# A change to a kernel

A Trainium2 kernel in raw Bass. Each change is traced through the code before it is run; then its result is given, and at the end why.

## The kernel

This version passes the check below. Parts that the changes do not touch are left out, as marked.

~~~python
import concourse.bass as bass
from concourse import mybir
from contextlib import ExitStack
fp32 = mybir.dt.float32
f32r = mybir.dt.float32r
bf16 = mybir.dt.bfloat16
i32 = mybir.dt.int32
u32 = mybir.dt.uint32
ALU = mybir.AluOpType
ACT = mybir.ActivationFunctionType
AX = mybir.AxisListType
P = 128
GR = 4
NT = GR * P
LAYERS = 3
QUAD = 4
UNITS = QUAD * LAYERS
def build(nc, x, adj, W, w_ih, w_hh, b_ih, b_hh, W1, b1, Wg, bg, Wd, bd, out):
    GRAPHS = x.shape[0]
    GROUPS = GRAPHS // GR
    QUADS = GROUPS // QUAD
    TOK = GRAPHS * P
    HID = W1.shape[1]
    KC = HID // P
    CT = P // KC
    E = Wd.shape[0]
    EPS = 1e-5
    REGION = TOK + P
    ROW = P + 4
    MEAN, RSTD, PROB, TOKEN = P, P + 1, P + 2, P + 3
    SLOTS = (TOK + E * (P - 1)) // P
    SGROUPS = -(-SLOTS // GR)
    FINE = SGROUPS - 3
    RING = 6
    NOBODY = 1 << 20
    EARLY = 8
    ACT_ROWS = 3
    EARLY_SG = (EARLY * GR - E + 1) // GR
    EARLY_SLOTS = EARLY_SG * GR
    LATE_SLOTS = SLOTS - EARLY_SLOTS
    h_out = out.rearrange("a n c -> (a n) c")
    sorted_rows = nc.dram_tensor("sorted_rows", ((E + 1) * REGION, ROW), fp32).ap()
    ctx = ExitStack()
    with ctx:
        def sb(name, shape, dt=fp32):
            return ctx.enter_context(nc.sbuf_tensor(name, shape, dt))
        def sem(name):
            return ctx.enter_context(nc.semaphore(name))
        ident = sb("ident", [P, P])
        half = sb("half", [P, QUAD * GR])
        before = sb("before", [P, P], bf16)
        ones = sb("ones", [P, P], bf16)
        blank, wake = sb("blank", [P, NT], bf16), sb("wake", [P, 1])
        wraw = sb("wraw", [P, 9, P])
        wT = sb("wT", [P, 6, P])
        whh_hi, whh_lo = sb("whh_hi", [P, 3 * P], f32r), sb("whh_lo", [P, 3 * P], f32r)
        wf_hi, wf_lo = sb("wf_hi", [P, LAYERS, 3 * P], f32r), sb("wf_lo", [P, LAYERS, 3 * P], f32r)
        w1raw = sb("w1raw", [P, HID])
        w1_hi, w1_lo = sb("w1_hi", [P, HID], f32r), sb("w1_lo", [P, HID], f32r)
        b1c = sb("b1c", [P, KC])
        wg_sb = sb("wg_sb", [P, KC, CT])
        wd_sb = sb("wd_sb", [P, E * KC * P])
        bd_bc = sb("bd_bc", [P, E * P])
        bg_bc = sb("bg_bc", [P, E])
        bi, bh = sb("bi", [P, 3]), sb("bh", [P, 3])
        bsum = sb("bsum", [P, 3])
        xrow = sb("xrow", [P, GRAPHS, ROW])
        xres = xrow[:, :, 0:P]
        adj_i = sb("adj_i", [P, GRAPHS, P], i32)
        A = sb("A", [P, QUAD, NT], f32r)
        hT = sb("hT", [P, QUAD, NT])
        hT_hi, hT_lo = sb("hT_hi", [P, QUAD, NT], f32r), sb("hT_lo", [P, QUAD, NT], f32r)
        hn_hi, hn_lo = sb("hn_hi", [P, 2, NT], f32r), sb("hn_lo", [P, 2, NT], f32r)
        ag_hi, ag_lo = sb("ag_hi", [P, 2, NT], f32r), sb("ag_lo", [P, 2, NT], f32r)
        r_sb, cand = sb("r_sb", [P, 2, NT]), sb("cand", [P, 2, NT])
        n_sb, diff = sb("n_sb", [P, 2, NT]), sb("diff", [P, 2, NT])
        z_sb = sb("z_sb", [P, QUAD, NT])
        xn = sb("xn", [P, QUAD, NT])
        stats = sb("stats", [P, QUAD, GR, 6])
        mv = sb("mv", [P, QUAD, GR, 2])
        shift_by = sb("shift_by", [P, QUAD, GR])
        ids = sb("ids", [P, GRAPHS], i32)
        lgT = sb("lgT", [P, 2, GR, CT])
        lg4 = sb("lg4", [P, 2, GR, E])
        sh, mt = (sb(n, [P, 2, GR, E]) for n in ("sh", "mt"))
        oh = sb("oh", [P, 2, GR + 1, E], bf16)
        th, num, den, ex, rk = (sb(n, [P, 2, GR, E]) for n in ("th", "num", "den", "ex", "rk"))
        gshift = sb("gshift", [P, GRAPHS])
        gstats = sb("gstats", [P, 2, GR, 6])
        mx, mv8, ssum, posf = (sb(n, [P, 2, GR]) for n in ("mx", "mv8", "ssum", "posf"))
        pos = sb("pos", [P, GROUPS, GR], u32)
        rev = sb("rev", [P, GR, E])
        ecap = sb("ecap", [P, E])
        base = sb("base", [P, E])
        iot = sb("iot", [P, GR * E], i32)
        ecap_i = sb("ecap_i", [P, E], i32)
        tri_i = sb("tri_i", [P, E, E], i32)
        tri = sb("tri", [P, E, E])
        slot_i, slot = sb("slot_i", [P, 1], i32), sb("slot", [P, 1])
        nf, nblk, cum, skip, le = (sb(n, [P, E]) for n in ("nf", "nblk", "cum", "skip", "le"))
        ni = sb("ni", [P, E], i32)
        cumt = sb("cumt", [P, E, E])
        esum, rsum = sb("esum", [P, 1]), sb("rsum", [P, 1])
        used = sb("used", [P, E + 1])
        room, shift = sb("room", [P, E]), sb("shift", [P, E])
        first_used = sb("first_used", [P, 1])
        tab = sb("tab", [P, 3])
        tables = sb("tables", [1, 3, P], i32)
        row_tab, wd_tab, bd_tab = (tables[:, k, :] for k in range(3))
        pad_tab = sb("pad_tab", [1, E], i32)
        padrow = sb("padrow", [P, ROW])
        adj_f = adj_i[:, :, :].rearrange("p g n -> p (g n)").bitcast(fp32)
        HT = adj_f[:, 0:2 * KC * NT].rearrange("p (b k n) -> p b k n", b=2, k=KC)
        rows = adj_f[:, 2 * KC * NT:2 * KC * NT + RING * GR * ROW].rearrange(
            "p (b s r) -> p b s r", b=RING, s=GR)
        home = sb("home", [P, SGROUPS, GR], u32)
        yb = r_sb[:, :, :].rearrange("p b (s c) -> p b s c", s=GR)
        yo = cand[:, :, :].rearrange("p b (s c) -> p b s c", s=GR)
        bank = [ctx.enter_context(nc.psum_tensor(f"bank{i}", [P, NT], fp32)) for i in range(8)]
        pR, pZ, pGH, pGI, pAG, pT, pF, pX = bank
        WF = (pGI, pF, pX)
        LG = (pX, pAG)
        TAB = pF[0:1, P:4 * P]
        hh_in, ih_in, wl_in = sem("hh_in"), sem("ih_in"), sem("wl_in")
        ffn_in = sem("ffn_in")
        padded = sem("padded")
        b_in = sem("b_in")
        x_in, adj_in = [sem("x_in"), sem("x_in_odd")], [sem("adj_in"), sem("adj_in_odd")]
        passed = sem("passed")
        blank_ok = sem("blank_ok")
        c_id, c_msk, c_gp, c_dv = sem("c_id"), sem("c_msk"), sem("c_gp"), sem("c_dv")
        hh_tr, ih_tr, wl_tr, wt_sb, wf_ps = (sem(n) for n in ("hh_tr", "ih_tr", "wl_tr", "wt_sb", "wf_ps"))
        whi_done, wlo_done = sem("whi_done"), sem("wlo_done")
        w1_hi_done, w1_lo_done = sem("w1_hi_done"), sem("w1_lo_done")
        hh_ps, r_ps, z_ps, in_ps, ag_ps, t_ps, f_ps = (
            sem(n) for n in ("hh_ps", "r_ps", "z_ps", "in_ps", "ag_ps", "t_ps", "f_ps"))
        aghi_ok, r_ok, z_ok, n_ok, hnhi_ok, hthi_ok, h0_ok, h0hi_ok, x0hi_ok = (
            sem(n) for n in ("aghi_ok", "r_ok", "z_ok", "n_ok", "hnhi_ok", "hthi_ok", "h0_ok", "h0hi_ok", "x0hi_ok"))
        aglo_ok, h_ok, hnlo_ok, h0lo_ok, rhn_ok, cand_ok, x1_ok, adj_ok = (
            sem(n) for n in ("aglo_ok", "h_ok", "hnlo_ok", "h0lo_ok", "rhn_ok", "cand_ok", "x1_ok", "adj_ok"))
        bn_ok, mv_ok, var_ok, rstd_ok, xn_ok, shift_ok = (
            sem(n) for n in ("bn_ok", "mv_ok", "var_ok", "rstd_ok", "xn_ok", "shift_ok"))
        diff_ok, zd_ok, htlo_ok, x0lo_ok, x0lo_first = (
            sem(n) for n in ("diff_ok", "zd_ok", "htlo_ok", "x0lo_ok", "x0lo_first"))
        g_bn, g_mv, g_rstd, g_xn, g_t, g_xhi, g_xlo, g_w1, g_h, g_lg, g_lgT = (
            sem("g_" + n) for n in ("bn", "mv", "rstd", "xn", "t", "xhi", "xlo", "w1", "h", "lg", "lgT"))
        g_dve, g_sh, g_oh, g_th, g_rk, g_prob, g_pos, g_out, g_pdve, g_place, g_base = (
            sem("g_" + n) for n in ("dve", "sh", "oh", "th", "rk", "prob", "pos", "out", "pdve", "place", "base"))
        g_xn_act, g_shift = sem("g_xn_act"), sem("g_shift")
        g_tok, g_nw, g_lg4 = sem("g_tok"), sem("g_nw"), sem("g_lg4")
        g_early, g_late = g_out, sem("g_out_late")
        tb, t_ch, tab_ps, tab_ok, pad_ok = sem("tb"), sem("t_ch"), sem("tab_ps"), sem("tab_ok"), sem("pad_ok")
        t_made, t_ends, t_zero, t_used, t_late = (sem("t_" + n) for n in ("made", "ends", "zero", "used", "late"))
        e_in, e_xn, e_t, e_xhi, e_xlo, e_w1, e_h, e_y, e_yb, e_yo, e_out = (
            sem("e_" + n) for n in ("in", "xn", "t", "xhi", "xlo", "w1", "h", "y", "yb", "yo", "out"))
        e_home = sem("e_home")
        e_out = [e_out, sem("e_out_odd")]
        e_in = [e_in] + [sem(f"e_in{n}") for n in range(1, RING)]
        def hold(eng, s, value):
            if not isinstance(value, int) or value > 0:
                eng.wait_ge(s, value)
        def places(engine, row, sg, top):
            _, found = nc.values_load_multi_w_load_instructions(row[0:1, sg * GR:sg * GR + slots(sg)], engines=(engine,),
                                                                min_val=0, max_val=top)
            return found
        def settle(eng):
            eng.sem_inc(passed, 1)
        UN = UNITS * QUADS
        KINDS = {"all": (0, 1, 2), "first": (0,), "later": (1, 2), "inner": (0, 1), "last": (2,)}
        def layer(u):
            return (u % UNITS) // QUAD
        def exists(u):
            return 0 <= u < UN
        def first(u):
            return exists(u) and layer(u) == 0
        def made(kind, u):
            return sum(1 for v in range(u + 1) if layer(v) in KINDS[kind])
        def group(u):
            return (u // UNITS) * QUAD + u % QUAD
        def graph0(u):
            return group(u) * GR
        def ahead(s):
            return (3, 3, 2, 1, 3) if s < 3 else (9, 8, 5, 2, 2)
        STATS, SCALE, NORMAL, SPLIT, EDGES = range(5)
        EARLY_STATS = GROUPS - QUAD
        GATE_STATS = 3 + UNITS
        def before_gate(g):
            return GATE_STATS + (g // QUAD) * UNITS + (g % QUAD) * 2
        FIRST_STEPS = 3
        RETIRE = (6, 12)
        DVE_LOW = (0, 2)
        ACT_UNITS = 2
        FFN_WEIGHTS = UN - 9
        GATE_ROWS = UN - 7
        def landed(n, ways):
            return (n // ways + 1) * (GR * 16)
        def inside(s, n):
            return 0 <= s < n
        FFN_LOADS = 16 * 6
        def slots(sg):
            return min(GR, SLOTS - sg * GR)
        def cols(sg):
            return slots(sg) * P
        def sent(half):
            return sum(slots(sg) for sg in range(SGROUPS) if sg % 2 == half)
        block = ctx.enter_context(nc.Block())
        @block.sync
        def _(sp):
            xv = x.rearrange("g n c -> n g c")
            av = adj.rearrange("g s t -> s g t")
            def load_x(g):
                sp.dma_start(xres[:, g * GR:(g + 1) * GR, :], xv[:, g * GR:(g + 1) * GR, :]).then_inc(x_in[g % 2], 16)
            def load_adj(g):
                sp.dma_start(adj_i[:, g * GR:(g + 1) * GR, :], av[:, g * GR:(g + 1) * GR, :]).then_inc(adj_in[g % 2], 16)
            load_x(0)
# ... lines 216 to 233 left out
            def load_rows(sg):
                start = places(mybir.EngineType.SP, row_tab, sg, E * REGION)
                if sg >= RING:
                    sp.wait_ge(e_yo, (sg - RING + 1) * GR)
                for j in range(slots(sg)):
                    sp.dma_start(rows[:, sg % RING, j, :], sorted_rows[bass.ds(start[j], P), :]).then_inc(
                        e_in[sg % RING], 16)
            sp.wait_ge(tab_ok, 1)
            sp.wait_ge(g_early, EARLY * GR * 16)
            for sg in range(RING):
                load_rows(sg)
# ... lines 245 to 248 left out
            for sg in range(RING, EARLY_SG):
                load_rows(sg)
            sp.wait_ge(tab_ok, 2)
            sp.wait_ge(g_late, (GROUPS - EARLY) * GR * 16)
            sp.wait_ge(pad_ok, (E + 1) * 16)
            for sg in range(EARLY_SG, SGROUPS):
# ... lines 255 to 258 left out
        def _(pool):
# ... lines 260 to 279 left out
            def first_rows_low(u):
                hold(pool, x0hi_ok, made("first", u))
                nc.gpsimd.tensor_tensor(hn_lo[:, u % 2, :], xn[:, u % QUAD, :],
                                        hn_hi[:, u % 2, :].bitcast(fp32), ALU.subtract).then_inc(x0lo_ok, 1)
            def old_state(u):
                g, b = u % QUAD, u % 2
                hold(pool, n_ok, made("all", u))
                nc.gpsimd.tensor_tensor(diff[:, b, :], hT[:, g, :], n_sb[:, b, :], ALU.subtract).then_inc(diff_ok, 1)
                hold(pool, diff_ok, made("all", u))
                nc.gpsimd.tensor_tensor(diff[:, b, :], z_sb[:, g, :], diff[:, b, :], ALU.mult).then_inc(zd_ok, 1)
            def first_step(s):
                if s == 0:
                    first_rows_low(1)
                    row_scale(2)
                if s == 1:
                    row_scale(3)
                    old_state(0)
                if s == 2:
                    first_rows_low(3)
                    old_state(1)
                    state_low(0)
            def state_low(u):
                hold(pool, hthi_ok, made("inner", u))
                nc.gpsimd.tensor_tensor(hT_lo[:, u % QUAD, :], hT[:, u % QUAD, :], hT_hi[:, u % QUAD, :].bitcast(fp32),
                                        ALU.subtract).then_inc(htlo_ok, 1)
# ... lines 305 to 342 left out
            def gate_step(s):
                g = s - 3
                if s == 3:
                    row_scales(QUADS - 1)
                if inside(g, GROUPS):
                    if g == 0:
                        pool.wait_ge(g_tok, 1)
                    pool.wait_ge(g_prob, g + 1)
                    pool.wait_ge(g_pos, g + 1)
                    settle(pool)
                    for j in range(GR):
                        nc.gpsimd.indirect_dma_start(
                            out=sorted_rows, out_offset=bass.IndirectOffsetOnAxis(ap=pos[:, g, j:j + 1], axis=0),
                            in_=xrow[:, g * GR + j, :], in_offset=None).then_inc(g_early if g < EARLY else g_late, 16)
            def step(s):
                if inside(s - 1, SGROUPS):
                    b = (s - 1) % 2
                    pool.wait_ge(e_home, s)
                    for j in range(slots(s - 1)):
                        pool.wait_ge(e_yo, (s - 1) * GR + j + 1)
                        settle(pool)
                        nc.gpsimd.indirect_dma_start(
                            out=h_out, out_offset=bass.IndirectOffsetOnAxis(
                                ap=home[:, s - 1, j:j + 1], axis=0),
                            in_=yo[:, b, j, :], in_offset=None, bounds_check=TOK - 1, oob_is_err=False).then_inc(e_out[b], 16)
# ... lines 368 to 380 left out
        def _(pe):
            def three(o, w_hi, w_lo, x_hi, x_lo, start, stop):
                nc.tensor.matmul(o, w_hi, x_hi, start=start, stop=False)
                nc.tensor.matmul(o, w_hi, x_lo, start=False, stop=False)
                return nc.tensor.matmul(o, w_lo, x_hi, start=False, stop=stop)
            def weight_turned(k, o, done):
                for j in range(3):
                    last = nc.tensor.transpose(o[:, j * P:(j + 1) * P], wraw[:, 3 * k + j, :], ident[:])
                last.then_inc(done, 1)
            def fused(l):
                nc.tensor.matmul(WF[l][:, 0:3 * P], wT[:, 3 + l, :], wT[:, 0:3, :].rearrange("p g e -> p (g e)"),
                                 start=True, stop=True).then_inc(wf_ps, 1)
# ... lines 393 to 419 left out
            def rehearse(count):
                for _ in range(count):
                    nc.tensor.matmul(pAG[:], blank[:, 0:P], blank[:], start=True, stop=True)
# ... lines 423 to 457 left out
                    hold(pe, x1_ok, made("last", u - 1))
                    for j in range(GR):
                        last = nc.tensor.transpose(pF[:, j * P:(j + 1) * P], hT[:, u % QUAD, j * P:(j + 1) * P], ident[:])
                    last.then_inc(f_ps, 1)
                u = s + 1
                if exists(u) and s >= FIRST_STEPS:
                    unit_turned(u)
                if u == UN:
                    turned(0)
                if exists(s):
                    hold(pe, aghi_ok, made("all", s))
                    hold(pe, aglo_ok, made("all", s))
                    if s == 0:
                        pe.wait_ge(whi_done, 2)
                        pe.wait_ge(wlo_done, 2)
                    if s == QUAD:
                        pe.wait_ge(whi_done, LAYERS + 1)
                        pe.wait_ge(wlo_done, LAYERS + 1)
                    for k, (o, done) in enumerate(((pR, r_ps), (pZ, z_ps), (pGI, in_ps))):
                        if k == 2:
                            hold(pe, cand_ok, made("all", s - 1))
                        w = slice(k * P, (k + 1) * P)
                        three(o[:], wf_hi[:, layer(s), w], wf_lo[:, layer(s), w], ag_hi[:, b, :], ag_lo[:, b, :],
                              start=(k == 2), stop=True).then_inc(done, 1)
                if s < FIRST_STEPS:
                    unit_turned(u)
                if s == 0:
                    fused(1)
                    fused(2)
                if exists(u):
                    neighbours(u)
            def turned(g):
                pe.wait_ge(g_xn_act, g + 1)
                if g >= ACT_ROWS:
                    pe.wait_ge(g_xn, g - ACT_ROWS + 1)
                hold(pe, g_xlo, g)
                for j in range(GR):
                    last = nc.tensor.transpose(pT[:, j * P:(j + 1) * P], xn[:, g % 4, j * P:(j + 1) * P], ident[:])
                last.then_inc(g_t, 1)
            HB = (pR, pZ, pGH, pGI)
            def hidden(xb, chunks, done, n=NT):
                for k in chunks:
                    w = slice(k * P, (k + 1) * P)
                    three(HB[k][:, 0:n], w1_hi[:, w], w1_lo[:, w], hT_hi[:, xb, 0:n], hT_lo[:, xb, 0:n],
                          start=True, stop=True).then_inc(done, 1)
            def gate_step(s):
                if inside(s + 1, GROUPS):
                    turned(s + 1)
                if s == EARLY + 4:
                    table(1)
                if s + 1 == GROUPS:
                    hold(pe, g_xlo, GROUPS)
                    turned_rows(0)
                if s == GROUPS:
                    rows_ready(0)
                    pe.wait_ge(g_h, GROUPS * KC - 2)
                    hidden(0, (0, 1), e_w1)
                    turned_rows(1)
                if inside(s, GROUPS):
                    if s == 0:
                        pe.wait_ge(w1_hi_done, 1)
                        pe.wait_ge(w1_lo_done, 1)
                        for read in (r_ok, z_ok, rhn_ok, cand_ok):
                            pe.wait_ge(read, UN)
                    pe.wait_ge(g_xhi, s + 1)
                    pe.wait_ge(g_xlo, s + 1)
                    hold(pe, g_h, s * KC - 2)
                    hidden(s % 2, (0, 1), g_w1)
                if inside(s - 1, GROUPS):
                    if s == 1:
                        pe.wait_ge(ffn_in, FFN_LOADS)
                    pe.wait_ge(g_h, s * KC)
                    hold(pe, g_lgT, s - 2)
                    for k in range(KC):
                        quarter = HT[:, (s - 1) % 2, k, :].rearrange("p (g q t) -> p q g t", g=GR, q=P // CT)
                        for q in range(P // CT):
                            last = nc.tensor.matmul(LG[(s - 1) % 2][q * CT:(q + 1) * CT, 0:P], wg_sb[:, k, :], quarter[:, q, :, :],
                                                    start=(k == 0), stop=(k == KC - 1), tile_position=(0, q * CT))
                    last.then_inc(g_lg, 1)
                if inside(s, GROUPS):
                    hold(pe, g_h, s * KC)
                    hidden(s % 2, (2, 3), g_w1)
                if s == GROUPS:
                    pe.wait_ge(g_h, GROUPS * KC)
                    hidden(0, (2, 3), e_w1)
                if inside(s - 2, GROUPS):
                    b = (s - 2) % 2
                    if s == 2:
                        pe.wait_ge(c_msk, 3)
                        pe.wait_ge(x1_ok, GROUPS)
                    pe.wait_ge(g_oh, s - 1)
                    hold(pe, g_pos, s - 2)
                    nc.tensor.matmul(pF[:, 0:(GR + 1) * E], before[:], oh[:, b, :, :].rearrange("p g e -> p (g e)"),
                                     start=True, stop=False)
                    for j in range(1, GR + 1):
                        last = nc.tensor.matmul(pF[:, j * E:(GR + 1) * E], ones[:],
                                                oh[:, b, 0:GR + 1 - j, :].rearrange("p g e -> p (g e)"),
                                                start=False, stop=(j == GR))
                    last.then_inc(g_rk, 1)
            def table(n):
                pe.wait_ge(t_made, n * 3)
                hold(pe, tab_ok, n - 1)
                for k in range(3):
                    last = nc.tensor.matmul(TAB[:, k * P:(k + 1) * P], tab[:, k:k + 1], ident[:],
                                            start=True, stop=True)
                last.then_inc(tab_ps, 1)
            def rows_ready(sg):
                pe.wait_ge(e_xhi, sg + 1)
                pe.wait_ge(e_xlo, sg + 1)
                hold(pe, e_h, sg * KC)
            def turned_rows(sg):
                pe.wait_ge(e_xn, sg * GR + slots(sg))
                for j in range(slots(sg)):
                    last = nc.tensor.transpose(pT[:, j * P:(j + 1) * P], xn[:, sg % 2, j * P:(j + 1) * P], ident[:])
                last.then_inc(e_t, 1)
            held = []
            def weights_at(sg):
                if sg == 0:
                    pe.wait_ge(tab_ok, 1)
                if sg == EARLY_SG:
                    pe.wait_ge(tab_ok, 2)
                return places(mybir.EngineType.PE, wd_tab, sg, (E - 1) * KC * P)
            def expert(sg, j, o, at):
                for k in range(KC):
                    last = nc.tensor.matmul(o, HT[:, sg % 2, k, j * P:(j + 1) * P], wd_sb[:, bass.ds(at + k * P, P)],
                                            start=(k == 0), stop=(k == KC - 1))
                return last
            def slot_alone(sg, j, at):
                n = sg * GR + j
                k = n - FINE * GR
                hold(pe, e_yb, n - 2 if k >= 3 else (0, (FINE - 1) * GR, FINE * GR)[k])
                expert(sg, j, YB[(n - FINE * GR) % 3][:, 0:P], at[j]).then_inc(e_y, 1)
            YB = (pF, pAG, pX)
            def step(s):
                if inside(s, SGROUPS):
                    rows_ready(s)
                    hidden(s % 2, (0, 1), e_w1)
                    at = weights_at(s - 1)
                    hidden(s % 2, (2, 3), e_w1)
                    if s == SGROUPS - 2:
                        held.append(weights_at(s))
                if inside(s + 1, SGROUPS):
                    turned_rows(s + 1)
                if inside(s - 1, SGROUPS):
                    o = (pX, pAG)[(s - 1) % 2]
                    if s - 1 < 2:
                        pe.wait_ge(g_lgT, GROUPS - 1 + (s - 1))
                    pe.wait_ge(e_h, s * KC)
                    if s - 1 < FINE:
                        hold(pe, e_yb, (s - 2) * GR)
                        for j in range(GR):
                            last = expert(s - 1, j, o[:, j * P:(j + 1) * P], at[j])
                        last.then_inc(e_y, GR)
                    else:
                        for j in range(GR):
                            slot_alone(s - 1, j, at)
            def last_rows():
                one, two = SGROUPS - 2, SGROUPS - 1
                at_one = held[0]
                rows_ready(two)
                slot_alone(one, 0, at_one)
                hidden(two % 2, (0,), e_w1, cols(two))
                at_two = weights_at(two)
                slot_alone(one, 1, at_one)
                hidden(two % 2, (1, 2), e_w1, cols(two))
                slot_alone(one, 2, at_one)
                hidden(two % 2, (3,), e_w1, cols(two))
                slot_alone(one, 3, at_one)
                pe.wait_ge(e_h, SGROUPS * KC)
                for j in range(slots(two)):
                    slot_alone(two, j, at_two)
            opening()
            for s in range(UN):
                step_gnn(s)
            for s in range(3):
                step_gnn(UN + s)
                gate_step(s)
            for s in range(3, GROUPS + 1):
                gate_step(s)
            step(1)
            gate_step(GROUPS + 1)
            step(2)
            table(2)
            for s in range(3, SGROUPS - 1):
                step(s)
            last_rows()
        @block.scalar
        def _(act):
            act.dma_start(wraw[:, 0:3, :], w_ih.rearrange("(g p) e -> p g e", p=P)).then_inc(ih_in, 16)
            act.dma_start(wraw[:, 6:9, :], W.rearrange("l d e -> d l e")).then_inc(wl_in, 16)
            act.dma_start(bi[:], b_ih.rearrange("(k p) -> p k", p=P), allow_slow_non_contiguous=True).then_inc(b_in, 16)
            act.dma_start(bh[:], b_hh.rearrange("(k p) -> p k", p=P), allow_slow_non_contiguous=True).then_inc(b_in, 16)
            def fused_high(l):
                act.wait_ge(wf_ps, l + 1)
                nc.scalar.activation(wf_hi[:, l, :], WF[l][:, 0:3 * P], ACT.Copy).then_inc(whi_done, 1)
# ... lines 653 to 667 left out
            def new_state(u):
                hold(act, cand_ok, made("all", u))
                nc.scalar.activation(n_sb[:, u % 2, :], cand[:, u % 2, :], ACT.Tanh, bias=bi[:, 2:3]).then_inc(n_ok, 1)
            def normalise(u):
                act.wait_ge(shift_ok, 2 * (made("first", u) - ACT_UNITS))
                for j in range(GR):
                    last = nc.scalar.activation(xn[:, u % QUAD, j * P:(j + 1) * P], xres[:, graph0(u) + j, :], ACT.Identity,
                                                bias=shift_by[:, u % QUAD, j:j + 1], scale=mv[:, u % QUAD, j, 1:2])
                last.then_inc(xn_ok, 1)
            def gate_rows(g, part):
                act.wait_ge(g_shift, 2 * (g // QUAD + 1))
                for j in (2 * part, 2 * part + 1):
                    at = g * GR + j
                    last = nc.scalar.activation(xn[:, g % 4, j * P:(j + 1) * P], xres[:, at, :], ACT.Identity,
                                                bias=gshift[:, at:at + 1], scale=xrow[:, at, RSTD:PROB])
                if part == 1 or g >= ACT_ROWS:
                    last.then_inc(g_xn_act, 1)
            def rows_high(u):
                hold(act, xn_ok, made("first", u))
                nc.scalar.activation(hn_hi[:, u % 2, :], xn[:, u % QUAD, :], ACT.Copy).then_inc(x0hi_ok, 1)
            def rows_turned_high(u):
                hold(act, t_ps, made("all", u))
                nc.scalar.activation(hT_hi[:, u % QUAD, :], pT[:], ACT.Copy).then_inc(h0hi_ok, 1)
            def reset(u):
                hold(act, r_ps, made("all", u))
                nc.scalar.activation(r_sb[:, u % 2, :], pR[:], ACT.Sigmoid, bias=bsum[:, 0:1]).then_inc(r_ok, 1)
            def update(u):
                hold(act, z_ps, made("all", u))
                nc.scalar.activation(z_sb[:, u % QUAD, :], pZ[:], ACT.Sigmoid, bias=bsum[:, 1:2]).then_inc(z_ok, 1)
# ... lines 697 to 746 left out
            def turned_high(g):
                act.wait_ge(g_t, g + 1)
                nc.scalar.activation(hT_hi[:, g % 2, :], pT[:], ACT.Copy).then_inc(g_xhi, 1)
            def gelus(hb, s, chunks, ready, done, n=NT):
                for k in chunks:
                    hold(act, ready, s * KC + k + 1)
                    nc.scalar.activation(HT[:, hb, k, 0:n], HB[k][:, 0:n], ACT.Gelu, bias=b1c[:, k:k + 1]).then_inc(done, 1)
            HB = (pR, pZ, pGH, pGI)
            def gate_step(s):
                if s > 0 and inside(s + 1, GROUPS):
                    turned_high(s + 1)
                if s + 1 == GROUPS:
                    expert_high(0)
                if s == GROUPS:
                    gelus(0, 0, (0, 1), e_w1, e_h)
                    expert_high(1)
                if inside(s, GROUPS):
                    hold(act, g_lg, s - 1)
                    gelus(s % 2, s, (0, 1), g_w1, g_h)
                if s == 0:
                    turned_high(1)
                    new_state(UN - 1)
                if inside(s + 3, GROUPS):
                    gate_rows(s + 3, 0)
                if inside(s - 2, GROUPS):
                    b = (s - 2) % 2
                    act.wait_ge(g_sh, s - 1)
                    hold(act, g_prob, s - 3)
                    nc.scalar.activation(th[:, b, :, :], sh[:, b, :, :], ACT.Tanh, scale=0.5).then_inc(g_th, 1)
                if inside(s, GROUPS):
                    gelus(s % 2, s, (2, 3), g_w1, g_h)
                if s == GROUPS:
                    gelus(0, 0, (2, 3), e_w1, e_h)
            def expert_high(sg):
                n = cols(sg)
                act.wait_ge(e_t, sg + 1)
                nc.scalar.activation(hT_hi[:, sg % 2, 0:n], pT[:, 0:n], ACT.Copy).then_inc(e_xhi, 1)
            def step(s):
                hold(act, e_y, (s - 1) * GR)
                gelus(s % 2, s, range(KC), e_w1, e_h, cols(s))
                if inside(s + 1, SGROUPS):
                    expert_high(s + 1)
# ... lines 789 to 796 left out
        def _(dve):
# ... lines 798 to 801 left out
            def row_stats(u, part):
                dve.wait_ge(x_in[group(u) % 2], (group(u) // 2 + 1) * 16)
                for j in part:
                    last = nc.vector.bn_stats(stats[:, u % QUAD, j, :], xres[:, graph0(u) + j, :])
                if part[-1] == GR - 1:
                    last.then_inc(bn_ok, 1)
            def row_moments(u):
                dve.wait_ge(bn_ok, made("first", u))
                for j in range(GR):
                    last = nc.vector.bn_aggr(mv[:, u % QUAD, j, :], stats[:, u % QUAD, j, :])
                last.then_inc(mv_ok, 1)
            def normalise(u, j):
                return stt(xn[:, u % QUAD, j * P:(j + 1) * P], xres[:, graph0(u) + j, :], mv[:, u % QUAD, j, 0:1],
                           mv[:, u % QUAD, j, 1:2].to_broadcast([P, P]), ALU.subtract, ALU.mult)
            def gate_stats(g, j):
                return nc.vector.bn_stats(gstats[:, g % 2, j, :], xres[:, g * GR + j, :])
            def gate_measured(g):
                dve.wait_ge(x1_ok, g + 1)
                for j in range(GR):
                    last = gate_stats(g, j)
                last.then_inc(g_bn, 1)
                gate_moments(g)
            def gate_moments(g):
                dve.wait_ge(g_bn, g + 1)
                for j in range(GR):
                    last = nc.vector.bn_aggr(xrow[:, g * GR + j, MEAN:PROB], gstats[:, g % 2, j, :])
                last.then_inc(g_mv, 1)
            def gate_normal(g, j):
                at = g * GR + j
                return stt(xn[:, g % 4, j * P:(j + 1) * P], xres[:, at, :], xrow[:, at, MEAN:RSTD],
                           xrow[:, at, RSTD:PROB].to_broadcast([P, P]), ALU.subtract, ALU.mult)
            def turned_low(g):
                dve.wait_ge(g_xhi, g + 1)
                tt(hT_lo[:, g % 2, :], pT[:], hT_hi[:, g % 2, :].bitcast(fp32), ALU.subtract).then_inc(g_xlo, 1)
            def adjacency(u):
                dve.wait_ge(adj_in[group(u) % 2], (group(u) // 2 + 1) * 16)
                ts(A[:, u % QUAD, :].rearrange("p (g n) -> p g n", g=GR),
                   adj_i[:, graph0(u):graph0(u) + GR, :], 0, None, ALU.not_equal).then_inc(adj_ok, 1)
            def first_rows_low(u):
                dve.wait_ge(h0hi_ok, made("first", u))
                tt(hT_lo[:, u % QUAD, :], pT[:], hT_hi[:, u % QUAD, :].bitcast(fp32), ALU.subtract).then_inc(h0lo_ok, 1)
            def fused_low(l):
                dve.wait_ge(whi_done, l + 2)
                tt(wf_lo[:, l, :], WF[l][:, 0:3 * P], wf_hi[:, l, :].bitcast(fp32), ALU.subtract).then_inc(wlo_done, 1)
            def rows_low_early(u):
                dve.wait_ge(x0hi_ok, made("first", u))
                tt(hn_lo[:, u % 2, :], xn[:, u % QUAD, :], hn_hi[:, u % 2, :].bitcast(fp32), ALU.subtract).then_inc(x0lo_first, 1)
# ... lines 849 to 887 left out
            def neighbours_low(u):
                hold(dve, aghi_ok, made("all", u))
                tt(ag_lo[:, u % 2, :], pAG[:], ag_hi[:, u % 2, :].bitcast(fp32), ALU.subtract).then_inc(aglo_ok, 1)
            def reset(u):
                hold(dve, r_ok, made("all", u))
                stt(cand[:, u % 2, :], pGH[:], bh[:, 2:3], r_sb[:, u % 2, :], ALU.add, ALU.mult).then_inc(rhn_ok, 1)
            def candidate(u):
                hold(dve, in_ps, made("all", u))
                hold(dve, rhn_ok, made("all", u))
                tt(cand[:, u % 2, :], pGI[:], cand[:, u % 2, :], ALU.add).then_inc(cand_ok, 1)
            def state(u):
                hold(dve, zd_ok, made("all", u))
                tt(hT[:, u % QUAD, :], n_sb[:, u % 2, :], diff[:, u % 2, :], ALU.add).then_inc(h_ok, 1)
            def normal_rows(u):
                dve.wait_ge(rstd_ok, made("first", u))
                for j in range(GR):
                    last = normalise(u, j)
                last.then_inc(xn_ok, 1)
# ... lines 906 to 908 left out
                def residual(u):
                    hold(dve, f_ps, made("last", u))
                    gx = xres[:, graph0(u):graph0(u) + GR, :]
                    tt(gx, pF[:].rearrange("p (g n) -> p g n", g=GR), gx, ALU.add).then_inc(x1_ok, 1)
                def rows_low(u):
                    if layer(u) == 0:
                        hold(dve, h0hi_ok, made("first", u))
                        tt(hT_lo[:, u % QUAD, :], pT[:], hT_hi[:, u % QUAD, :].bitcast(fp32), ALU.subtract).then_inc(h0lo_ok, 1)
                    else:
                        hold(dve, hnhi_ok, made("later", u))
                        tt(hn_lo[:, u % 2, :], pT[:], hn_hi[:, u % 2, :].bitcast(fp32), ALU.subtract).then_inc(hnlo_ok, 1)
# ... lines 920 to 944 left out
                        gate_stats(g, 0)
                        gate_stats(g, 1)
                    if s == before_gate(g) + 1:
                        gate_stats(g, 2)
                        gate_stats(g, 3).then_inc(g_bn, 1)
            def between(s):
                for g in range(EARLY_STATS):
                    if s == before_gate(g) + (4, 3, 3, 2)[g % QUAD]:
                        gate_moments(g)
                w = s - FFN_WEIGHTS
                if w == 0:
                    nc.vector.tensor_copy(rev[:].rearrange("p g e -> p (g e)"), iot[:]).then_inc(tb, 1)
                    ts(tri[:], tri_i[:], 0.0, None, ALU.is_ge).then_inc(t_ch, 1)
                if w == 1:
                    dve.wait_ge(w1_hi_done, 1)
                    tt(w1_lo[:], w1raw[:], w1_hi[:].bitcast(fp32), ALU.subtract).then_inc(w1_lo_done, 1)
                if w == 2:
                    nc.vector.tensor_copy(slot[:], slot_i[:]).then_inc(t_ch, 1)
                    ts(ecap[:], ecap_i[:], float(REGION), None, ALU.mult).then_inc(tb, 1)
                    ts(base[:], ecap_i[:], float(REGION), None, ALU.mult).then_inc(tb, 1)
                if w == 5:
                    nc.vector.tensor_copy(xrow[:, :, TOKEN], ids[:]).then_inc(g_tok, 1)
            ROUTE, PLACE, SOFT = 3, 3, 4
            def gate_step(s):
                if s == 2:
                    dve.wait_ge(x1_ok, GROUPS)
                    dve.wait_ge(tb, 3)
                    dve.wait_ge(ffn_in, FFN_LOADS)
                route, place = inside(s - 2, GROUPS), inside(s - 3, GROUPS)
                turn, norm = inside(s + 1, GROUPS), inside(s + 3, GROUPS)
                measured = GROUPS - 1
                stat = s == 2
                b, d = (s - 2) % 2, (s - 3) % 2
                n, m, k = (s - 2) * ROUTE, (s - 3) * PLACE, (s - 2) * SOFT
                lg = lg4[:, b, :, :]
                if s == 0:
                    gate_measured(GROUPS - 4)
                    gate_measured(GROUPS - 3)
                if s == 1:
                    gate_measured(GROUPS - 2)
                if route:
                    dve.wait_ge(g_lg, s - 1)
                    nc.vector.transpose(lgT[:, b, :, :].rearrange("p g c -> p (g c)"), LG[b][:, 0:P]).then_inc(g_lgT, 1)
                if route and not place:
                    dve.wait_ge(g_lgT, s - 1)
                    tt(lg, lgT[:, b, :, 0:E], bg_bc[:].unsqueeze(1).to_broadcast([P, GR, E]), ALU.add).then_inc(g_lg4, 1)
                    dve.wait_ge(g_lg4, s - 1)
                    red(mx[:, b, :], lg, AX.X, ALU.max).then_inc(g_dve, 1)
                if place:
                    dve.wait_ge(g_rk, s - 2)
                    tt(rk[:, d, :, :], pF[:, 0:GR * E].rearrange("p (g e) -> p g e", g=GR),
                       base[:].unsqueeze(1).to_broadcast([P, GR, E]), ALU.add).then_inc(g_place, 1)
                if route and place:
                    dve.wait_ge(g_lgT, s - 1)
                    tt(lg, lgT[:, b, :, 0:E], bg_bc[:].unsqueeze(1).to_broadcast([P, GR, E]), ALU.add).then_inc(g_lg4, 1)
                if route and place:
                    dve.wait_ge(g_lg4, s - 1)
                    red(mx[:, b, :], lg, AX.X, ALU.max).then_inc(g_dve, 1)
                if stat:
                    gate_stats(measured, 0)
                if route:
                    dve.wait_ge(g_dve, n + 1)
                    tt(sh[:, b, :, :], lg, mx[:, b, :].unsqueeze(2).to_broadcast([P, GR, E]),
                       ALU.subtract).then_inc(g_sh, 1)
                if place:
                    dve.wait_ge(g_place, m + 1)
                    tt(base[:], pF[:, GR * E:(GR + 1) * E], base[:], ALU.add).then_inc(g_base, 1)
                    tt(rk[:, d, :, :], rk[:, d, :, :], oh[:, d, 0:GR, :], ALU.mult).then_inc(g_place, 1)
                if stat:
                    gate_stats(measured, 1)
                if route:
                    dve.wait_ge(g_sh, s - 1)
                    stt(mt[:, b, :, :], sh[:, b, :, :], 0.0, rev[:], ALU.is_ge, ALU.mult).then_inc(g_dve, 1)
                if place:
                    dve.wait_ge(g_place, m + 2)
                    red(posf[:, d, :], rk[:, d, :, :], AX.X, ALU.add).then_inc(g_place, 1)
                if stat:
                    gate_stats(measured, 2)
                if route:
                    dve.wait_ge(g_dve, n + 2)
                    red(mv8[:, b, :], mt[:, b, :, :], AX.X, ALU.max).then_inc(g_dve, 1)
                if place:
                    dve.wait_ge(g_place, m + 3)
                    nc.vector.tensor_copy(pos[:, s - 3, :], posf[:, d, :]).then_inc(g_pos, 1)
                if stat:
                    gate_stats(measured, 3).then_inc(g_bn, 1)
                if route:
                    dve.wait_ge(g_dve, n + 3)
                    tt(oh[:, b, 0:GR, :], mt[:, b, :, :], mv8[:, b, :].unsqueeze(2).to_broadcast([P, GR, E]),
                       ALU.is_equal).then_inc(g_oh, 1)
                if stat:
                    gate_moments(measured)
                if turn:
                    turned_low(s + 1)
                if s + 1 in (GROUPS, GROUPS + 1):
                    split_rows(s + 1 - GROUPS)
                if s == EARLY + 3:
                    full_blocks_placed()
                if route:
                    dve.wait_ge(g_th, s - 1)
                    ts(den[:, b, :, :], th[:, b, :, :], -1.0, 1.0, ALU.mult, ALU.add).then_inc(g_pdve, 1)
                if norm:
                    dve.wait_ge(g_rstd, (s + 3) // QUAD + 1)
                    gate_normal(s + 3, 2)
                if route:
                    dve.wait_ge(g_pdve, k + 1)
                    nc.vector.reciprocal(num[:, b, :, :], den[:, b, :, :]).then_inc(g_pdve, 1)
                if norm:
                    gate_normal(s + 3, 3).then_inc(g_xn, 1)
                if route:
                    dve.wait_ge(g_pdve, k + 2)
                    stt(ex[:, b, :, :], th[:, b, :, :], 1.0, num[:, b, :, :], ALU.add, ALU.mult).then_inc(g_pdve, 1)
                if route:
                    dve.wait_ge(g_pdve, k + 3)
                    red(ssum[:, b, :], ex[:, b, :, :], AX.X, ALU.add).then_inc(g_pdve, 1)
                if route:
                    dve.wait_ge(g_pdve, k + 4)
                    nc.vector.reciprocal(xrow[:, (s - 2) * GR:(s - 1) * GR, PROB], ssum[:, b, :]).then_inc(g_prob, 1)
                if place:
                    dve.wait_ge(g_base, s - 2)
            def tabled(first, count, nth):
                dve.wait_ge(tab_ps, nth)
                nc.vector.tensor_copy(tables[:, :, first:first + count],
                                      TAB.rearrange("o (k p) -> o k p", k=3)[:, :, 0:count]).then_inc(tab_ok, 1)
            def full_blocks_counted():
                tt(nf[:], base[:], ecap[:], ALU.subtract).then_inc(t_ch, 1)
                dve.wait_ge(t_ch, 3)
                nc.vector.tensor_copy(ni[:], nf[:]).then_inc(t_ch, 1)
                dve.wait_ge(t_ch, 4)
                ts(ni[:], ni[:], 7, None, ALU.arith_shift_right).then_inc(t_ch, 1)
                dve.wait_ge(t_ch, 5)
                nc.vector.tensor_copy(nblk[:], ni[:]).then_inc(t_ch, 1)
                dve.wait_ge(t_ch, 6)
                tt(cumt[:], tri[:], nblk[:].unsqueeze(1).to_broadcast([P, E, E]), ALU.mult).then_inc(t_ch, 1)
                ts(skip[:], nblk[:], float(-P), float(REGION), ALU.mult, ALU.add).then_inc(t_ch, 1)
                dve.wait_ge(t_ch, 8)
                red(cum[:], cumt[:], AX.X, ALU.add).then_inc(t_ch, 1)
                dve.wait_ge(t_ch, 9)
                ts(le[:], cum[:], slot[:, 0:1], None, ALU.is_le).then_inc(t_ch, 1)
                tt(room[:], nblk[:], cum[:], ALU.subtract).then_inc(t_ch, 1)
            def full_blocks_placed():
                dve.wait_ge(t_ch, 11)
                red(esum[:], le[:], AX.X, ALU.add).then_inc(t_ch, 1)
                tt(cum[:], le[:], skip[:], ALU.mult).then_inc(t_ch, 1)
                dve.wait_ge(t_ch, 13)
                red(rsum[:], cum[:], AX.X, ALU.add).then_inc(t_ch, 1)
                ts(tab[:, 1:2], esum[:], float(E - 1), float(KC * P), ALU.min, ALU.mult).then_inc(t_made, 1)
                ts(tab[:, 2:3], esum[:], float(E - 1), float(P), ALU.min, ALU.mult).then_inc(t_made, 1)
                dve.wait_ge(t_ch, 14)
                stt(rsum[:], slot[:], float(P), rsum[:], ALU.mult, ALU.add).then_inc(t_ch, 1)
                dve.wait_ge(t_ch, 15)
                ts(tab[:, 0:1], rsum[:], float(E * REGION), None, ALU.min).then_inc(t_made, 1)
                ts(room[:], room[:], float(EARLY_SLOTS), 0.0, ALU.add, ALU.max).then_inc(t_used, 1)
                dve.wait_ge(t_used, 1)
                dve.wait_ge(t_zero, 1)
                tt(used[:, 0:E], room[:], nblk[:], ALU.min).then_inc(t_used, 1)
                dve.wait_ge(t_used, 2)
                tt(shift[:], used[:, 1:E + 1], used[:, 0:E], ALU.subtract).then_inc(t_used, 1)
                ts(first_used[:], used[:, 0:1], float(P), None, ALU.mult).then_inc(t_used, 1)
                dve.wait_ge(t_used, 3)
                ts(shift[:], shift[:], float(P), None, ALU.mult).then_inc(t_used, 1)
            def rest():
                nc.vector.tensor_copy(pad_tab[:], base[0:1, :]).then_inc(t_ends, 1)
                tt(nf[:], base[:], ecap[:], ALU.subtract).then_inc(t_late, 1)
                dve.wait_ge(t_late, 1)
                ts(ni[:], nf[:], float(P - 1), None, ALU.add).then_inc(t_late, 1)
                dve.wait_ge(t_late, 2)
                ts(ni[:], ni[:], 7, None, ALU.arith_shift_right).then_inc(t_late, 1)
                dve.wait_ge(t_late, 3)
                nc.vector.tensor_copy(nf[:], ni[:]).then_inc(t_late, 1)
                dve.wait_ge(t_late, 4)
                tt(nblk[:], nf[:], used[:, 0:E], ALU.subtract).then_inc(t_late, 1)
                dve.wait_ge(t_late, 5)
                tt(cumt[:], tri[:], nblk[:].unsqueeze(1).to_broadcast([P, E, E]), ALU.mult).then_inc(t_late, 1)
                ts(skip[:], nblk[:], float(-P), float(REGION), ALU.mult, ALU.add).then_inc(t_late, 1)
                dve.wait_ge(t_late, 7)
                dve.wait_ge(t_used, 5)
                red(cum[:], cumt[:], AX.X, ALU.add).then_inc(t_late, 1)
                tt(skip[:], skip[:], shift[:], ALU.add).then_inc(t_late, 1)
                dve.wait_ge(t_late, 9)
                ts(le[:], cum[:], slot[:, 0:1], None, ALU.is_le).then_inc(t_late, 1)
                dve.wait_ge(t_late, 10)
                red(esum[:], le[:], AX.X, ALU.add).then_inc(t_late, 1)
                tt(cum[:], le[:], skip[:], ALU.mult).then_inc(t_late, 1)
                dve.wait_ge(t_late, 12)
                red(rsum[:], cum[:], AX.X, ALU.add).then_inc(t_late, 1)
                ts(tab[:, 1:2], esum[:], float(E - 1), float(KC * P), ALU.min, ALU.mult).then_inc(t_made, 1)
                ts(tab[:, 2:3], esum[:], float(E - 1), float(P), ALU.min, ALU.mult).then_inc(t_made, 1)
                dve.wait_ge(t_late, 13)
                stt(rsum[:], slot[:], float(P), rsum[:], ALU.mult, ALU.add).then_inc(t_late, 1)
                dve.wait_ge(t_late, 14)
                ts(tab[:, 0:1], rsum[:], first_used[:, 0:1], float(E * REGION), ALU.add, ALU.min).then_inc(t_made, 1)
            def split_rows(sg):
                n = cols(sg)
                dve.wait_ge(e_xhi, sg + 1)
                tt(hT_lo[:, sg % 2, 0:n], pT[:, 0:n], hT_hi[:, sg % 2, 0:n].bitcast(fp32), ALU.subtract).then_inc(e_xlo, 1)
            def rows_normal(sg):
                b, r = sg % 2, sg % RING
                dve.wait_ge(e_in[r], landed(sg, RING) - (GR - slots(sg)) * 16)
                hold(dve, e_t, sg - 1)
                for j in range(slots(sg)):
                    ts(xn[:, b, j * P:(j + 1) * P], rows[:, r, j, 0:P], rows[:, r, j, MEAN:MEAN + 1],
                       rows[:, r, j, RSTD:RSTD + 1], ALU.subtract, ALU.mult).then_inc(e_xn, 1)
            def step(s):
                fine = s - 1 >= FINE
                if inside(s + 1, SGROUPS) and not fine:
                    split_rows(s + 1)
                if inside(s + 2, SGROUPS):
                    rows_normal(s + 2)
                if inside(s - 1, SGROUPS):
                    b, r = (s - 1) % 2, (s - 1) % RING
                    o = (pX, pAG)[b]
                    if s >= 3:
                        dve.wait_ge(e_out[b], landed(s - 3, 2))
                    if s - 1 == 0:
                        dve.wait_ge(tab_ok, 1)
                    if s - 1 == EARLY_SG:
                        dve.wait_ge(tab_ok, 2)
                    at = places(mybir.EngineType.DVE, bd_tab, s - 1, (E - 1) * P)
                    nc.vector.tensor_copy(home[:, s - 1, 0:slots(s - 1)], rows[:, r, 0:slots(s - 1), TOKEN]).then_inc(e_home, 1)
                    def product(j, y):
                        tt(yb[:, b, j, :], y, bd_bc[:, bass.ds(at[j], P)], ALU.add).then_inc(e_yb, 1)
                    def result(j):
                        dve.wait_ge(e_yb, (s - 1) * GR + j + 1)
                        stt(yo[:, b, j, :], yb[:, b, j, :], rows[:, r, j, PROB:PROB + 1], rows[:, r, j, 0:P],
                            ALU.mult, ALU.add).then_inc(e_yo, 1)
                    if fine:
                        for j in range(slots(s - 1)):
                            n = (s - 1) * GR + j
                            dve.wait_ge(e_y, n + 1)
                            product(j, YB[(n - FINE * GR) % 3][:, 0:P])
                            result(j)
                            if j == 0 and inside(s + 1, SGROUPS):
                                split_rows(s + 1)
                    else:
                        dve.wait_ge(e_y, s * GR)
                        product(0, o[:, 0:P])
                        for j in range(1, GR):
                            product(j, o[:, j * P:(j + 1) * P])
                            result(j - 1)
                        result(GR - 1)
            YB = (pF, pAG, pX)
            opening()
            for s in range(FIRST_STEPS):
                first_step(s)
            for s in range(FIRST_STEPS, UN):
                step_gnn(s)
            for s in range(3):
                step_gnn(UN + s)
                gate_step(s)
            for s in range(3, EARLY + 3):
                gate_step(s)
            full_blocks_counted()
            gate_step(EARLY + 3)
            tabled(0, EARLY_SLOTS, 1)
            for s in range(EARLY + 4, GROUPS - 1):
                gate_step(s)
            rows_normal(0)
            gate_step(GROUPS - 1)
            rows_normal(1)
            gate_step(GROUPS)
            rows_normal(2)
            gate_step(GROUPS + 1)
            step(1)
            gate_step(GROUPS + 2)
            rest()
            step(2)
            tabled(EARLY_SLOTS, LATE_SLOTS, 2)
            for s in range(3, SGROUPS + 1):
                step(s)
_INS = ['x', 'adj', 'L0_gnn_weight', 'L0_gnn_w_ih', 'L0_gnn_w_hh', 'L0_gnn_b_ih', 'L0_gnn_b_hh',
        'L0_ffn_W1', 'L0_ffn_b1', 'L0_ffn_Wg', 'L0_ffn_bg', 'L0_ffn_Wd', 'L0_ffn_bd']
def kernel(**inputs):
    import numpy as _np
    import concourse.bacc as _bacc
    from concourse import mybir as _mybir
    from concourse.bass_utils import run_bass_kernel_spmd as _run
    nc = _bacc.Bacc("TRN2", target_bir_lowering=False, num_devices=1)
    arrays, args = {}, []
    for name in _INS:
        a = _np.ascontiguousarray(inputs[name])
        arrays[f"in_{name}_dram"] = a
        args.append(nc.dram_tensor(f"in_{name}_dram", a.shape, _mybir.dt.from_np(a.dtype), kind="ExternalInput").ap())
    shape = inputs['x'].shape
    args.append(nc.dram_tensor("out_0_dram", shape, _mybir.dt.float32, kind="ExternalOutput").ap())
    build(nc, *args)
    r = _run(nc, [arrays], core_ids=[0])
    return r.results[0]["out_0_dram"]
~~~

## The check

Each version is built for the chip and then run in the instruction-level simulator with its race detector on. The run must end, and the outputs must be finite and agree with the reference within bounds. A version can fail by a data race, a semaphore race, a deadlock, NaN or inf, wrong values, a read of memory that it has not written, or a refusal by the build. The simulator fills memory that was never written with NaN and refuses most reads of bytes that still belong to an earlier tile.

## Change 1, to the kernel above

~~~diff
--- before.py
+++ after.py
@@ -1034,6 +1034,8 @@
                        ALU.is_equal).then_inc(g_oh, 1)
                 if stat:
                     gate_moments(measured)
+                if s == EARLY + 4:
+                    tabled(0, EARLY_SLOTS, 1)
                 if turn:
                     turned_low(s + 1)
                 if s + 1 in (GROUPS, GROUPS + 1):
@@ -1196,7 +1198,6 @@
                 gate_step(s)
             full_blocks_counted()
             gate_step(EARLY + 3)
-            tabled(0, EARLY_SLOTS, 1)
             for s in range(EARLY + 4, GROUPS - 1):
                 gate_step(s)
             rows_normal(0)
~~~

### Trace

1. The diff by hunk.
 - Hunk 1 adds `if s == EARLY + 4: tabled(0, EARLY_SLOTS, 1)` to the Vector `gate_step`, after the `g_oh` increment and `gate_moments`, before `turned_low`. It touches `tab_ps`, `tab_ok`, `tables` and `TAB = pF[0:1, P:4 * P]`.
 - Hunk 2 removes the same call between `gate_step(EARLY + 3)` and the loop that starts at `EARLY + 4`. With it goes `dve.wait_ge(tab_ps, 1)` at that point.

2. Is the call still made exactly once? `EARLY + 4` is 12. The loop `range(EARLY + 4, GROUPS - 1)` starts at 12. HID = 128·KC, and four hidden banks give KC = 4. GROUPS is not printed as a number, but later calls also go through `gate_step`, so s = 12 is met once as long as it is a real step. `tab_ok` still goes 0→1 here and 1→2 in the later `tabled`.

3. Could the moved wait deadlock? Vector step 12 first needs `g_lg` 11 and `g_rk` 10; Tensor step 11 delivers both. `tabled` then needs `tab_ps` 1, from `table(1)` in Tensor step 12. Before that, `turned(13)` needs `g_xn_act` 14, `g_xn` 11 and `g_xlo` 13. ScalarE step 10 gives the first, Vector step 10 the second, and `turned_low(12)` in Vector step 11 the third. `t_made` 3 comes from `full_blocks_placed` in step 11. All precede the new wait, so no cycle arises.

4. Are the data of `tables` in time? SP waits for `tab_ok` 1 before `load_rows(0)`, PE waits for it in `weights_at(0)`, and DVE in `step(1)`. The table bytes in `TAB` are next written by `table(2)`, which holds on `tab_ok` 1. Later rank matmuls write only columns 0 to (GR+1)·E. With 128 columns as the border, E up to 25 keeps them off the table bytes. E is not printed, but byte overlap is not needed for what follows.

5. What did the removed wait order? Bank `pF` holds both the rank results and `TAB`. Previously Vector could not enter step 12 until `tab_ps` was 1, so `table(1)` had finished writing `pF` before the step-12 reads. Now Vector step 12 runs `dve.wait_ge(g_rk, 10)`, then `tt(rk..., pF[:, 0:GR * E] ...)`, later `tt(base[:], pF[:, GR * E:(GR + 1) * E] ...)`. `g_rk` 10 comes from the end of Tensor step 11. Tensor goes on to `turned(13)` and `table(1)`, whose matmuls write partition 0 of `pF`.

6. Does any wait put those reads before `table(1)`? It waits for `t_made` 3, incremented in Vector step 11, and `hold(pe, tab_ok, 0)` waits for nothing. The waits of `turned(13)` in step 3 all concern Vector step 11 or earlier. Does any wait put `table(1)` before the reads? Only `tab_ps` would, and it is now waited for after them. The two sides are unordered: a TensorE write and a VectorE read in bank `pF`, quadrant 0. Disjoint columns do not help; the Trainium skill's PSUM page says two engines in one bank and quadrant at once collide even at disjoint columns.

7. The other side of the new position: the rank matmul of Tensor step 12 waits for `g_oh` 11 and `g_pos` 10. Both are incremented in Vector step 12 before the new `tabled` line. Formerly the table copy preceded these increments on the Vector queue. Now `nc.vector.tensor_copy(tables..., TAB...)` may read `pF` while Tensor writes `pF[:, 0:(GR + 1) * E]` with `before` and `ones`. Tensor does chunks of `hidden` and the logits in between, yet none of their waits names `tab_ok`. `turned_low(13)` follows the copy, but its `g_xlo` 14 is needed only by `pe.wait_ge(g_xlo, s + 1)` at s = 13; step 12 asks for 13. So this pair is unordered as well.

8. Do step-11 reads stay safe? Vector read `pF` for place 8 and waited for `g_base` before leaving step 11, and `t_made` for the table comes after the `base` read in a FIFO queue. Likewise `table(2)` follows `t_made` 6, made in `rest()` after the last place. These pairs are closed; only the moved call opens new ones.

9. Weighing: no deadlock, the operands are unchanged and legal, and values stay right if the accesses happen not to overlap. First met is the unordered pair `table(1)` against the step-12 `rk` and `base` reads, a few short instructions apart; second is the table copy against the rank matmul. The forecast is a PSUM bank conflict on `pF`, with the remaining doubt being whether disjoint columns of one bank get reported.

Verdict before the run: it fails with a data race (chance of passing: 13 in 100).

### Result

The version failed with a data race.

~~~text
PsumBankConflict: PSUM bank conflict (core 0): DVE READ(bank6) and the earlier PE WRITE(bank6) both use PSUM bank 6, partitions 0-31, and nothing orders them: the earlier instruction is PE instruction #1960 and engine DVE is only synchronized with PE instructions through #1953.
Prior Instruction I-5064 :  PE Matmult out=[dt.float32@bank6_set+384:[[512, 1], [1, 128]]] in=[dt.float32@ident_set:[[128, 128], [1, 128]], dt.float32@tab_set+2:[[3, 128], [1, 1]]] start_tensor_calc=True stop_tensor_calc=True tile_size=(128, 32) tile_position=(0, 0)  update:S[tab_ps]++1
Current Instruction I-10755 : DVE TensorTensor wait:S[g_rk]>=10 out=[dt.float32@rk_set+32:[[64, 128], [1, 32]]] in=[dt.float32@bank6_set:[[512, 128], [1, 32]], dt.float32@base_set:[[8, 128], [0, 4], [1, 8]]] op=AluOpType.add  update:S[g_place]++1
~~~

## Trying a fix

Step 6 found this fault: PE #1960 is the last `table(1)` matmul (`bank6_set+384`, `tab_ps`), and the DVE read is the step-12 `rk` add (`g_rk` 10). Step 7's pair, table copy against rank matmul, needs ordering too.

~~~diff
--- before.py
+++ after.py
@@ -505,4 +505,5 @@
                     turned(s + 1)
                 if s == EARLY + 4:
+                    pe.wait_ge(g_base, s - 2)
                     table(1)
                 if s + 1 == GROUPS:
@@ -548,4 +549,6 @@
                     pe.wait_ge(g_oh, s - 1)
                     hold(pe, g_pos, s - 2)
+                    if s == EARLY + 4:
+                        pe.wait_ge(tab_ok, 1)
                     nc.tensor.matmul(pF[:, 0:(GR + 1) * E], before[:], oh[:, b, :, :].rearrange("p g e -> p (g e)"),
                                      start=True, stop=False)
~~~

`g_base` 10 follows both step-12 reads of `pF`, so `table(1)` comes after them; `tab_ok` 1 puts the rank matmul after the moved copy. The new risk is deadlock. Vector reaches `g_base` 10 on `g_lg` 11 and `g_rk` 10, both from Tensor step 11, and its copy needs only `tab_ps` 1. Neither wait closes a cycle. Later increments of both semaphores follow the counted ones on the Vector queue. The left-out lines leave a small doubt. Chance of passing: 93 in 100.

The patched version passed the check.

The run confirms that the two waits together end the report without a deadlock; the patched version was not run on a chip. It cures the fault: `table(1)` follows both Vector reads, and the table copy precedes the rank matmul. The moved copy stays where the change put it. Given up is Tensor's freedom to run `table(1)` and the step-12 `hidden` before the `base` add. Neither wait was tested alone, so that the second is needed rests on reading the code, as in step 7, and not on a run.

## Why change 1 failed

The deciding rule, from the message and the Trainium skill's PSUM page, is that two engines need an order per bank and quadrant, whichever columns they use. Before the change, the `tab_ps` wait ahead of step 12 put `table(1)` before the reads, and the copy ahead of the `g_oh` and `g_pos` increments put it before the rank matmul. By that page, a chip raises the collision error and mostly returns wrong read data when they overlap in time; that was not run here.

The trace in hindsight. Step 6 decided it: no wait orders `table(1)` and the step-12 reads.

Step 7 is false in "is needed only by `pe.wait_ge(g_xlo, s + 1)` at s = 13": `hold(pe, g_xlo, g)` in `turned(14)` asks for 14 too, at the start of Tensor step 13. Its conclusion stands, as step 12 asks for 13.

The result settles the doubt over disjoint columns: they are reported. It also gives E = 8, so the rank output is 40 columns, below the table's 128. Step 2 assumed that step 12 exists, and the `g_rk` wait in the message confirms it. Step 7's second pair likely remained behind the first report; no run showed it alone. The patched version orders it with `pe.wait_ge(tab_ok, 1)`.

To carry over. When one engine's access to a PSUM bank is moved later past its other accesses to that bank, check which of them its semaphore wait used to order against another engine, and which of that engine's accesses the later position now meets, counting by bank and quadrant rather than by column.
